# A change to a kernel

A Trainium2 kernel in raw Bass. Each change is traced through the code before it is run; then its result is given, and at the end why.

## The inputs

From the reference program:

~~~python
kernel_name = 'mk_sandwich_d2_jaxref_r8_55eb37'
~~~

The reference program's inputs, by name, type and shape:

~~~text
L0_attn_x: float32 [2, 1024, 256]
L0_attn_wq: float32 [256, 256]
L0_attn_wk: float32 [256, 64]
L0_attn_wv: float32 [256, 64]
L0_attn_wo: float32 [256, 256]
L0_ffn_W_fc: float32 [1024, 256]
L0_ffn_W_proj: float32 [256, 1024]
L1_attn_W_in: float32 [256, 1216]
L1_attn_W_out: float32 [512, 256]
L1_attn_dt_bias: float32 [64]
L1_attn_A_log: float32 [64]
L1_attn_D_param: float32 [64]
L1_attn_B_bias: float32 [64, 64]
L1_attn_C_bias: float32 [64, 64]
L1_attn_rope_freqs: float32 [64, 32]
L1_attn_norm_w: float32 [512]
L1_ffn_factors: float32 [8, 256, 256]
L1_ffn_bias: float32 [256]
~~~

## The kernel

This version passes the check below. Parts that the changes do not touch are left out, as marked.

~~~python
from contextlib import ExitStack
import numpy as np
import concourse.bass as bass
from concourse import mybir
F32 = mybir.dt.float32
BF16 = mybir.dt.bfloat16
ALU = mybir.AluOpType
ACT = mybir.ActivationFunctionType
AX = mybir.AxisListType.X
P = 128
BLOCKS = 4
ARENA = 43392
C = 256
KC = C // P
EPS_LN = 1e-5
H0, G0, D0, WIN = 16, 4, 16, 32
HPG = H0 // G0
SPLIT = 6 * D0
NEG = -1e30
QX_BANKS = ((0, 1, 2), (3, 6, 7))
MAX_BANKS = (0, 1, 5)
X_BANKS = (0, 1, 2, 3, 2, 3, 2, 3)
EPS_FF = float(np.finfo(np.float32).eps)
HID, GROUP = 1024, 64
HK = HID // P
HEADS, HD, NS = 64, 8, 64
DI = HEADS * HD
ROT = NS // 2
EPS_SS = 1e-6
Q = 64
PAIRS = HEADS // 2
ROUND = 1.5 * 2.0 ** 23
RANK = 8
ROOTS = ("att", "att_a", "ff_a", "att_b", "ff_b", "ffq_0", "ffo_0", "ss_0", "ffq_1", "ffo_1", "ss_1", "bc_0", "bc_1",
         "gq_0", "go_0", "rk_0", "gq_1", "go_1", "rk_1", "out_0", "out_1")
def attention_plan(NT):
    def pieces(i):
        n = i + 1
        if n <= 4:
            nh = 4 // n
            return [(h, nh, 0, n) for h in range(0, H0, nh)]
        nh = 4 // (n - 4)
        return [p for h in range(0, H0, nh) for p in [(q, 1, 0, 4) for q in range(h, h + nh)] + [(h, nh, 4, n - 4)]]
# ... lines 44 to 70 left out
def late_slot(step):
    _, _, j, g = step
    q = j * G0 + g
    if q == 31:
        return 8
    return q // 3 if q % 3 == 2 and q < 24 else None
class Arena:
    def __init__(self, region):
        self.region, self.used = region, 0
    def take(self, *shape, dt=F32, parts=P):
        n = int(np.prod(shape))
        words = n if dt == F32 else (n + 1) // 2
        flat = self.region[0:parts, self.used:self.used + words]
        self.used += words
        if dt != F32:
            flat = flat.bitcast(dt)
        assert self.used <= self.region.shape[1], self.used
        if len(shape) == 1:
            return flat
        names = "abcdef"[:len(shape)]
        return flat.rearrange(f"p ({' '.join(names)}) -> p {' '.join(names)}", **dict(zip(names, shape)))
def build(nc, x, wq, wk, wv, wo, w_fc, w_proj, w_in, w_out, dt_bias, a_log, d_param, b_bias, c_bias, freqs, norm_w,
          factors, bias, ident_d, cos_d, sin_d, masks_d, reset_d, pick_d, spread_d, steps_d, heads_d, out):
    NB, T, _ = x.shape
    NT = T // P
# ... lines 96 to 99 left out
    with ctx:
        def sb(name, shape, dt=F32):
            return ctx.enter_context(nc.sbuf_tensor(name, shape, dt))
        def sem(name):
            return ctx.enter_context(nc.semaphore(name))
        PS = ctx.enter_context(nc.psum_tensor("PS", [P, 8, 512], F32))
        def psb(bank, n=1):
            return PS[:, bank, :].bitcast(BF16)
# ... lines 108 to 127 left out
        X = sb("X", [P, NT, C])
        S = sb("S", [P, NT, C])
        XN = S
        XT = sb("XT", [P, KC, T])
# ... lines 132 to 142 left out
        def sb(name, shape, dt=F32):
            return arena.take(*shape[1:], dt=dt, parts=shape[0])
        QT = sb("QT", [SPLIT + 3, H0, T], BF16)
        KT = sb("KT", [SPLIT + 3, G0, T], BF16)
        V = sb("V", [P, NT, G0, 32])
        VW = sb("VW", [P, NT, G0, 32])
        spare_at = arena.used
        QK = sb("QK", [P, 2, 20, D0])
        RA = sb("RA", [P, 20, D0])
        RB = sb("RB", [P, 20, D0])
# ... lines 153 to 155 left out
        QX = sb("QX", [P, 2, 20, 6, D0], BF16)
        MB = sb("MB", [P, H0, 2])
        NM = sb("NM", [P, H0])
        NR = sb("NR", [P, H0])
        MX = sb("MX", [P, 3, H0], BF16)
        MS = sb("MS", [3 * H0, P], BF16)
        ML = sb("ML", [P, H0])
        PL = sb("PL", [P, H0 * WIN])
        PLE = sb("PLE", [P, H0 * WIN])
        PLT = sb("PLT", [P, H0 * WIN])
        PB = sb("PB", [P, 2 * G0, 512])
        OG = sb("OG", [P, 512])
        OL2 = sb("OL2", [P, 2, 512])
        RG = sb("RG", [P, 2, H0])
        AG = sb("AG", [P, C])
        AL = sb("AL", [P, C])
        AG2 = sb("AG2", [P, C])
        ATT = sb("ATT", [P, KC, P])
# ... lines 174 to 176 left out
        HQ = arena.take(HK, 512)
        RL = arena.take(2, 512)
        YF = arena.take(KC, 512)
# ... lines 180 to 182 left out
        w1T_d = nc.dram_tensor("w1T_scratch", (P, KC * HID), F32, kind="Internal").ap()
        w2T_d = nc.dram_tensor("w2T_scratch", (P, HK * C), F32, kind="Internal").ap()
# ... lines 185 to 189 left out
        FE = arena.take(3, 8, P, dt=BF16, parts=PAIRS)
# ... lines 191 to 195 left out
        XF = arena.take(NT, C)
        arena.used = attention_used
        TW = arena.take(2, 2048)
        TA = arena.take(2, 2048)
        TWB = arena.take(2, 2048, dt=BF16)
        TR = arena.take(1024, dt=BF16)
        TG = arena.take(2, 32)
        TGB = arena.take(2, 32, dt=BF16)
        TH = arena.take(2, 32)
# ... lines 205 to 207 left out
        XS = arena.take(NT, DI)
        XV = arena.take(4, T)
        XW = arena.take(NT, DI)
        ELT = arena.take(NT, HEADS)
        CD = arena.take(PAIRS, T // Q)
        MV = arena.take(PAIRS // 4, T, dt=BF16)
        shared = arena.used
        BCD = arena.take(NT, 3 * NS)
        DT = arena.take(NT, 2, HEADS)
        DTA = arena.take(NT, HEADS)
        DTE = arena.take(NT, HEADS)
        arena.used = shared + 4 * T
        BSQ = arena.take(NT, 2 * NS)
        BN = arena.take(NT, 2 * NS)
        CUM = arena.take(T)
        LH = arena.take(T)
        LRES = BSQ.rearrange("p t n -> p (t n)")
        LP = arena.take(3, T, dt=BF16)
        arena.used = shared + 10 * T
        ELH = arena.take(T)
        WH = arena.take(T)
        LQ = arena.take(3, T, dt=BF16)
        LCH = arena.take(PAIRS, T // Q)
        WT = arena.take(NT, HEADS)
        RST = LQ.rearrange("p q t -> p (q t)").bitcast(F32)[:, 0:T]
        LN, LS = WH, CUM
# ... lines 234 to 241 left out
        BT = arena.take(2, NT, P)
        DD = arena.take(2, T)
        SS = arena.take(2, 16, 16)
        YT = arena.take(NT, 4, HD)
        YC = arena.take(2, 512)
        MT = S[:].rearrange("p t c -> p (t c)").rearrange("p (r t) -> p r t", r=2)
        arena.used = max(arena.used, setup_used, prep_used)
        DEC = arena.take(2, 16, 16)
        UI = arena.take(4, 2, 2, HD, NT)
        US = arena.take(2, NT, 2, 2, HD, 2)
        assert ternary_used <= arena.used, (ternary_used, arena.used)
        NL = arena.take(HEADS, Q, dt=BF16)
        steps = arena.take(T, dt=BF16)
        FZ = arena.take(PAIRS, P, dt=BF16)
        small_at = arena.used
        NFZ = arena.take(PAIRS, P, dt=BF16)
# ... lines 258 to 266 left out
        FR = arena.take(2, ROT, parts=PAIRS)
        FP = arena.take(3, 2, ROT, dt=BF16, parts=PAIRS)
# ... lines 269 to 271 left out
        SZ = arena.take(2, DI)
        GT = arena.take(2, DI // P, P)
        GQ = arena.take(DI)
        parts_d = nc.dram_tensor("parts_scratch", (P, 4, T), BF16, kind="Internal").ap()
        sources_d = nc.dram_tensor("sources_scratch", (HEADS, 3, T), BF16, kind="Internal").ap()
        turns_d = nc.dram_tensor("turns_scratch", (PAIRS, 3, 8, P), BF16, kind="Internal").ap()
# ... lines 278 to 361 left out
        s_tk = sem("decays_transposed")
        s_tkc = sem("decays_by_token_ready")
        s_lps = sem("parts_stored")
        s_fe = sem("turn_rates_ready")
        s_fes = sem("turn_rates_stored")
        s_fz = sem("turn_weights_loaded")
        s_fzz = sem("turn_weights_zeroed")
        s_kw = sem("loop_constants_loaded")
        s_kc = sem("loop_constants_ready")
        s_nl = sem("decay_weights_loaded")
        s_mv0 = sem("first_rows_loaded")
        s_mv = sem("rows_loaded")
        s_prep = sem("token_factors_ready")
        s_zm = sem("phases_ready")
        s_nz = sem("negative_turn_weights_ready")
        s_t1 = sem("sines_ready")
        s_t2 = [sem("swapped_loaded_0"), sem("swapped_loaded_1")]
        s_pm = sem("products_ready")
        s_bb = sem("rotated_b_ready")
        s_bc = sem("rotated_ready")
        s_tb = sem("b_transposed")
# ... lines 383 to 390 left out
        s_d0 = sem("chunk_decays_spread")
        s_yt = sem("pair_out_t_ready")
        s_yc = sem("pair_out_t_copied")
        s_yi = sem("pair_out_ready")
# ... lines 395 to 407 left out
        NLOAD = 13
        NFIRST = 7
        NCONST = 2
        LAST = PAIRS // 4 - 1
        def at(b, n, back=0):
            return b * PAIRS + (max(n - back, -1) + 1 if isinstance(n, int) else n - back + 1)
        def rooted(b, name):
            return b * len(ROOTS) + ROOTS.index(name) + 1
        @block.sync
        def _(sp):
# ... lines 418 to 457 left out
            for b in range(NB):
                for i in range(NT):
                    sp.wait_ge(s_ms, b * NT + i + 1)
                    for j in range(3):
                        sp.dma_start(QT[SPLIT + j:SPLIT + j + 1, :, i * P:(i + 1) * P],
                                     MS[j * H0:(j + 1) * H0, :]).then_inc(s_mr, 16)
                    if b > 0 and i == 1:
                        sp.wait_ge(s_qxt, (b + 1) * NT)
                        sp.wait_ge(s_wts, 32)
# ... lines 467 to 485 left out
                low = parts_d[HEADS:].rearrange("(i q) a t -> (q a) i t", q=8)
                def load_rows(lo, hi, done):
                    for q in range(3):
                        sp.dma_start(MV[32 * q:32 * q + 32, lo:hi], cum[:, lo:hi]).then_inc(done, 16)
                    sp.dma_start(MV[96:128, lo:hi], low[:, lo:hi]).then_inc(done, 16)
                def swap(n, k):
                    sp.wait_ge(s_t1, at(b, n))
                    for q in range(4):
                        sp.dma_start(T2[32 * q:32 * q + 32, k % 2, :],
                                     T1[32 * (q ^ 1):32 * (q ^ 1) + 32, k % 2, :]).then_inc(s_t2[k % 2], 16)
                load_rows(0, 1, s_mv0)
                sp.wait_ge(s_lq, b + 1)
                sp.dma_start(sources_d, LQ[64:128]).then_inc(s_lqs, 16)
                swap(0, 0)
                sp.wait_ge(s_lqs, (b + 1) * 16)
                for a in range(3):
                    sp.dma_start(NL[64 + 16 * a:80 + 16 * a], sources_d[:, a].rearrange("h (k s) -> k h s", s=Q)
                                 ).then_inc(s_nl, 16)
                load_rows(1, PAIRS // 4, s_mv)
                swap(1, 1)
                def slots(it, last):
                    for k in range(4):
                        if not (last and k >= 2):
                            swap(it * 4 + k + 2, k)
                slots(0, False)
                with sp.Fori(1, LAST) as it:
                    slots(it, False)
                slots(LAST, True)
                if b + 1 < NB:
                    sp.wait_ge(s_gg, b * NT + 1)
                    sp.dma_start(XF, xv(b + 1)).then_inc(s_x, 16)
                result = out[b:b + 1].rearrange("o (t p) c -> p (o t) c", p=P)
                for g in range(2):
                    sp.wait_ge(s_res, 2 * b + g + 1)
# ... lines 520 to 525 left out
        def _(pool):
# ... lines 527 to 619 left out
            def root(b, name, dst, lo=0, hi=NT):
                pool.wait_ge(s_va, rooted(b, name))
                nc.gpsimd.tensor_tensor(dst[:, lo:hi], var[:, lo:hi], power[:, lo:hi], ALU.pow).then_inc(s_rt, 1)
            def attention_constants():
                nc.gpsimd.memset(KT[SPLIT:SPLIT + 3, :, :], 1.0)
                pool.drain()
                for vt in (V, VW):
                    nc.gpsimd.memset(vt[:, :, :, D0 + 1:], 0.0)
                    pool.drain()
                    nc.gpsimd.memset(vt[:, :, :, D0:D0 + 1], 1.0)
                    pool.drain()
                pool.drain().then_inc(s_one, 1)
            attention_constants()
            for b in range(NB):
# ... lines 634 to 668 left out
                for g in range(2):
                    root(b, f"bc_{g}", rstd, NT * g, NT * g + NT)
                def slots(it):
                    for k in range(4):
                        n, r = it * 4 + k, k % 2
                        pool.wait_ge(s_pm, at(b, n))
                        nc.gpsimd.tensor_tensor(PB1[:, r], PB1[:, r], PB2, ALU.add).then_inc(s_bb, 1)
                slots(0)
                with pool.Fori(1, LAST) as it:
# ... lines 678 to 686 left out
        def _(act):
            def transposed_input(b, block, lo=0, hi=NT):
                for i in range(lo, hi):
                    act.wait_ge(s_xtp, b * BLOCKS * NT + block * NT + i + 1)
                    nc.scalar.copy(XT[:, :, i * P:(i + 1) * P],
                                   PS[:, 6 + i % 2, 0:KC * P].rearrange("p (k t) -> p k t", k=KC)).then_inc(s_xt, 1)
# ... lines 693 to 717 left out
            for b in range(NB):
# ... lines 719 to 749 left out
                for step in plan:
# ... lines 751 to 769 left out
                    elif kind == "flush":
                        act.wait_ge(s_pv, b * nunits + sum(s[0] == "score" and s[1] <= i for s in plan))
                        act.wait_ge(s_ot, b * NT + i)
                        nc.scalar.copy(OG[:], PS[:, 4, :]).then_inc(s_og, 1)
# ... lines 774 to 784 left out
                for half in range(2):
# ... lines 786 to 806 left out
                    for j in range(2):
                        act.wait_ge(s_y, b * 4 + half * 2 + j + 1)
                        i = half * 4 + 2 * j
                        nc.scalar.copy(S[:, i:i + 2, :].rearrange("p t c -> p (t c)"), PS[:, (7, 5)[j], :]).then_inc(s_s, 2)
                def copy_x(i):
                    act.wait_ge(s_ix, b * NT + i + 1)
                    nc.scalar.copy(XS[:, i, :], PS[:, X_BANKS[i], :]).then_inc(s_xc, 1)
                def copy_bc(i):
                    act.wait_ge(s_bdt, b * NT + i + 1)
                    nc.scalar.copy(XV[:, :, i * P:(i + 1) * P],
                                   PS[:, 6 + i % 2, :].rearrange("p (k t) -> p k t", k=4)).then_inc(s_xv, 1)
# ... lines 818 to 832 left out
                for i in (2, 3):
                    copy_x(i)
                copy_x(4)
                act.wait_ge(s_cum, b + 1)
                nc.scalar.activation(LN[64:128], PS[64:128, 4:6, :].rearrange("p k t -> p (k t)"), ACT.Ln,
                                     scale=float(NS) ** -0.5).then_inc(s_ln, 1)
                copy_x(5)
                for i in range(4):
                    copy_bc(i)
# ... lines 842 to 849 left out
                nc.scalar.copy(WT, PS[:, 2, :].rearrange("p (t h) -> p t h", t=NT))
                nc.scalar.activation(CD, PS[:, 3, :].rearrange("p (r k) -> p r k", r=PAIRS), ACT.Exp).then_inc(s_tkc, 1)
                def sines(n, k):
                    act.wait_ge(s_zm, at(b, n))
                    act.wait_ge(s_pm, at(b, n, 2))
                    nc.scalar.activation(T1[:, k % 2], PS[:, 0:2, :].rearrange("p k t -> p (k t)"), ACT.Sin,
                                         scale=-6.283185).then_inc(s_t1, 1)
                def spread_decays(n, k):
                    act.wait_ge(s_ss, at(b, n, 2))
                    nc.scalar.copy(DEC[:, k % 2, :, 1:16],
                                   CD[:, bass.ds(n, 1), 0:15].to_broadcast([P, 16, 15])).then_inc(s_d0, 1)
                def turn_copy(n, k, half):
                    act.wait_ge(s_tb, at(b, n, 1) * 2 + 1 + half)
                    act.wait_ge(s_zc, at(b, n, 2))
                    nc.scalar.copy(BT[:, k % 2, 4 * half:4 * half + 4].rearrange("p t n -> p (t n)"),
                                   PS[:, 4, :]).then_inc(s_btc, 1)
                def decays(n, k):
                    act.wait_ge(s_dp, at(b, n))
                    act.wait_ge(s_mt, at(b, n, 2))
                    nc.scalar.activation(DD[:, k % 2], PS[:, 0:2, :].rearrange("p k t -> p (k t)"),
                                         ACT.Exp).then_inc(s_de, 1)
                def out_copy(n, k):
                    act.wait_ge(s_yt, at(b, n))
                    act.wait_ge(s_yi, at(b, n, 2))
                    nc.scalar.copy(YC[:, k % 2], PS[:, 6, :]).then_inc(s_yc, 1)
                def inputs(n, k):
                    act.wait_ge(s_zc, at(b, n, 3))
                    act.wait_ge(s_yt, at(b, n, 3))
                    m = k // 2 % 2
                    x = XS[:, :, bass.ds(n * 16, 32)].rearrange("p t (r h d) -> p t r h d", r=2, h=2)
                    for c in range(2):
                        for h in range(2):
                            q, t = slice(64 * c, 64 * c + 64), slice(64 * h, 64 * h + 64)
                            nc.scalar.copy(UI[t, 2 * m:2 * m + 2, c, h].rearrange("p r d t -> p t r d"), x[q, :, :, h])
                    w = XW[:, :, bass.ds(n * 16, 32)].rearrange("p t (e d) -> p t e d", d=HD)
                    for c in range(2):
                        q = slice(64 * c, 64 * c + 64)
                        last = nc.scalar.copy(US[q, m, :, :, :, :, c].rearrange("p t r h d -> p t (r h) d"), w[q])
                    last.then_inc(s_u, 2)
                def slots(it, first, last):
                    for k in range(4):
                        n = it * 4 + k
                        spread_decays(n, k)
                        if not (last and k >= 2):
                            sines(n + 2, k)
                        turn_copy(n, k, 0)
                        if not (first and k == 0):
                            out_copy(n - 1, k + 3)
                        decays(n, k)
                        turn_copy(n, k, 1)
                        if k % 2 == 1 and not (last and k == 3):
                            inputs(n + 1, k + 1)
                sines(0, 0)
                copy_bc(NT - 1)
                for i in (6, 7):
                    copy_x(i)
                sines(1, 1)
                act.wait_ge(s_prep, b + 1)
                inputs(0, 0)
                slots(0, True, False)
                with act.Fori(1, LAST) as it:
                    slots(it, False, False)
                slots(LAST, False, True)
                out_copy(PAIRS - 1, 1)
                for i in range(NT + 2):
                    if i < NT:
                        act.wait_ge(s_zp, b * NT + i + 1)
# ... lines 917 to 932 left out
        def _(dve):
            def moments(src, lo=0, hi=NT, arrived=None):
                for i in range(lo, hi):
                    if arrived is not None:
                        dve.wait_ge(s_s, arrived + i + 1)
                    nc.vector.bn_stats(bst[:, i, :], src[:, i, :])
                dve.drain()
                for i in range(lo, hi):
                    nc.vector.bn_aggr(mv[:, i, :], bst[:, i, :])
                dve.drain()
            def root():
                dve.drain().then_inc(s_va, 1)
            def variance(lo=0, hi=NT):
                nc.vector.tensor_scalar(var[:, lo:hi], mv[:, lo:hi, 1], EPS_LN, None, ALU.add)
                root()
            def scaled_variance(lo, hi):
                w = slice(lo, hi)
                nc.vector.tensor_tensor(var[:, w], rstd[:, w], rstd[:, w], ALU.mult)
                dve.drain()
                nc.vector.tensor_tensor(var[:, w], var[:, w], mv[:, w, 1], ALU.mult)
                dve.drain()
                nc.vector.tensor_scalar(var[:, w], var[:, w], EPS_LN, None, ALU.add)
                root()
            def normalized(b, name, X=X, lo=0, hi=NT):
                dve.wait_ge(s_rt, rooted(b, name))
                for i in range(lo, hi):
                    nc.vector.tensor_scalar(XN[:, i, :], X[:, i, :], mv[:, i, 0:1], rstd[:, i:i + 1], ALU.subtract,
                                            ALU.mult).then_inc(s_xn, 1)
            def added(b, name, block, lo, hi, rms=False):
                w = slice(lo, hi)
                dve.wait_ge(s_rt, rooted(b, name))
                if rms:
                    nc.vector.tensor_tensor(coef[:, w], coef[:, w], rstd[:, w], ALU.mult)
                    dve.drain()
                for i in range(lo, hi):
                    nc.vector.scalar_tensor_tensor(X[:, i, :], S[:, i, :], coef[:, i:i + 1], X[:, i, :], ALU.mult, ALU.add)
                nc.vector.tensor_tensor(mcoef[:, block, w], mv[:, w, 0], coef[:, w], ALU.mult)
                dve.drain()
            def attention_norms(b, lo, hi, g):
                moments(S, lo, hi, b * BLOCKS * NT)
                variance(lo, hi)
                added(b, f"att_{g}", 0, lo, hi)
                moments(X, lo, hi)
                variance(lo, hi)
                normalized(b, f"ff_{g}", X, lo, hi)
            for b in range(NB):
# ... lines 979 to 1006 left out
                for step in plan:
# ... lines 1008 to 1041 left out
                    elif kind == "out1":
# ... lines 1043 to 1057 left out
                        dve.wait_ge(s_att, b * NT + i)
                        nc.vector.tensor_tensor(AG2[:], AG[:], AL[:], ALU.add).then_inc(s_at, 1)
                        if i == NT - 2:
                            dve.wait_ge(s_xr, b * 16)
                            attention_norms(b, 0, NT - 2, "a")
                attention_norms(b, NT - 2, NT, "b")
                for u in range(2 * HK):
                    if b == 0 and u == HK:
                        dve.wait_ge(s_fac, 32)
                        nc.vector.tensor_reduce(fsum[:], fac.rearrange("p k r e -> p k e r"), AX, ALU.add).then_inc(s_fs, 1)
                    dve.wait_ge(s_rl, b * 16 + u + 1)
                    nc.vector.tensor_tensor(hT[:, u % HK, (u // HK) * 512:(u // HK + 1) * 512], RL[:, u % 2],
                                            RL[:, u % 2], ALU.mult).then_inc(s_hh, 1)
                def step_inputs(g):
                    w = slice(4 * g, 4 * g + 4)
                    dve.wait_ge(s_inc, b * NT + 4 * g + 4)
                    nc.vector.tensor_tensor(DTA[:, w], BCD[:, w, 2 * NS:], dtb[:].unsqueeze(1).to_broadcast([P, 4, HEADS]),
                                            ALU.add).then_inc(s_ab, 1)
                def squares(g):
                    w = slice(4 * g, 4 * g + 4)
                    nc.vector.tensor_tensor(BSQ[:, w], BCD[:, w, 0:2 * NS], BCD[:, w, 0:2 * NS], ALU.mult)
                def bc_mean_square(g):
                    w, v = slice(4 * g, 4 * g + 4), slice(NT * g, NT * g + NT)
                    dve.drain()
                    nc.vector.tensor_reduce(var[:, v], BSQ[:, w].rearrange("p t (w n) -> p (t w) n", w=2), AX, ALU.add)
                    dve.drain()
                    nc.vector.tensor_scalar(var[:, v], var[:, v], 1.0 / NS, EPS_SS, ALU.mult, ALU.add)
                    root()
                def bc_normalized(g):
                    w, v = slice(4 * g, 4 * g + 4), slice(NT * g, NT * g + NT)
                    dve.wait_ge(s_rt, rooted(b, f"bc_{g}"))
                    nc.vector.tensor_tensor(BN[:, w].rearrange("p t (w n) -> p t w n", w=2),
                                            BCD[:, w, 0:2 * NS].rearrange("p t (w n) -> p t w n", w=2),
                                            rstd[:, v].rearrange("p (t w) -> p t w", w=2).unsqueeze(3).to_broadcast([P, 4, 2, NS]),
                                            ALU.mult).then_inc(s_bd, 1)
                def steps_twice(g):
                    w = slice(4 * g, 4 * g + 4)
                    for c in range(2):
                        last = nc.vector.scalar_tensor_tensor(DT[:, w, c], DTA[:, w], 1e-30, DTE[:, w], ALU.max, ALU.add)
                    last.then_inc(s_dt, 1)
                for half in range(2):
                    lo, hi = 4 * half, 4 * half + 4
                    dve.wait_ge(s_qs, b * 2 + half + 1)
                    nc.vector.tensor_scalar(var[:, lo:hi], PS[:, 4, lo:hi], 1.0 / HID, EPS_FF, ALU.mult, ALU.add)
                    root()
                    moments(S, lo, hi, b * BLOCKS * NT + NT)
# ... lines 1104 to 1122 left out
                dve.wait_ge(s_rst, (b + 1) * 16)
                nc.vector.tensor_tensor_scan(CUM, RST, PS[:, 4:6, :].rearrange("p k t -> p (k t)"), 0.0, ALU.mult, ALU.add).then_inc(s_cum, 1)
                dve.drain()
                nc.vector.tensor_scalar(LH, CUM, rate[:], None, ALU.mult).then_inc(s_sc, 1)
# ... lines 1127 to 1151 left out
                def weighted(lo, hi):
                    dve.wait_ge(s_xc, b * NT + hi)
                    return nc.vector.tensor_tensor(XW[:, lo:hi].rearrange("p t (h d) -> p (t h) d", d=HD),
                                                   XS[:, lo:hi].rearrange("p t (h d) -> p (t h) d", d=HD),
                                                   WT[:, lo:hi].rearrange("p t h -> p (t h)").unsqueeze(2).to_broadcast(
                                                       [P, (hi - lo) * HEADS, HD]), ALU.mult)
                dve.wait_ge(s_tkc, b + 1)
                weighted(0, 6)
                def products(n, k):
                    dve.wait_ge(s_t2[k % 2], b * PAIRS * 32 + (n - k % 2) * 32 + 64)
                    dve.wait_ge(s_g, at(b, n, 2))
                    dve.wait_ge(s_bb, at(b, n, 1))
                    dve.wait_ge(s_bc, at(b, n, 1))
                    dve.wait_ge(s_yt, at(b, n, 2))
                    g = lambda j: rows[:, j, bass.ds(n, 1)]
                    nc.vector.scalar_tensor_tensor(PB1[:, k % 2], XV[:, 0], g(0), T1[:, k % 2], ALU.add, ALU.mult)
                    nc.vector.scalar_tensor_tensor(PB2, XV[:, 1], g(1), T2[:, k % 2], ALU.add, ALU.mult)
                    nc.vector.scalar_tensor_tensor(PC1[:, k % 2], XV[:, 2], g(2), T1[:, k % 2], ALU.add, ALU.mult)
                    nc.vector.scalar_tensor_tensor(PC2, XV[:, 3], g(3), T2[:, k % 2], ALU.add, ALU.mult).then_inc(s_pm, 1)
                def rotated_c(n, k):
                    dve.wait_ge(s_pm, at(b, n))
                    nc.vector.tensor_tensor(PC1[:, k % 2], PC1[:, k % 2], PC2, ALU.add).then_inc(s_bc, 1)
                def mixing(n, k):
                    dve.wait_ge(s_g, at(b, n))
                    dve.wait_ge(s_de, at(b, n))
                    dve.wait_ge(s_yt, at(b, n, 2))
                    nc.vector.tensor_tensor(MT[:, k % 2].rearrange("p (k t) -> p k t", k=2), PS[:, 2:4, :],
                                            DD[:, k % 2].rearrange("p (k t) -> p k t", k=2), ALU.mult).then_inc(s_mt, 1)
                    dve.wait_ge(s_zc, at(b, n))
                    dve.wait_ge(s_d0, at(b, n))
                    nc.vector.tensor_tensor_scan(SS[:, k % 2].rearrange("p e k -> p (e k)"),
                                                 DEC[:, k % 2].rearrange("p e k -> p (e k)"),
                                                 PS[:, 5, 15:271], 0.0, ALU.mult, ALU.add).then_inc(s_ss, 1)
                def pair_outputs(n):
                    dve.wait_ge(s_yi, at(b, n + 1))
                    e = ELT[:, :, bass.ds(n * 2, 4)].unsqueeze(3).to_broadcast([P, NT, 4, HD])
                    y = PS[:, 7, :].rearrange("p (y t e d) -> p y t e d", y=2, t=NT, d=HD)
                    own = XS[:, :, bass.ds(n * 16, 32)].rearrange("p t (e d) -> p t e d", d=HD)
                    d = dpar[:, bass.ds(n * 2, 4)].unsqueeze(1).unsqueeze(3).to_broadcast([P, NT, 4, HD])
                    nc.vector.tensor_tensor(YT, y[:, 0], e, ALU.mult)
                    nc.vector.tensor_tensor(own, own, d, ALU.mult)
                    dve.drain()
                    nc.vector.tensor_tensor(YT, YT, y[:, 1], ALU.add)
                    dve.drain()
                    nc.vector.tensor_tensor(own, own, YT, ALU.add).then_inc(s_yd, 2)
                def slots(it, first, last):
                    for k in range(4):
                        n = it * 4 + k
                        if first and k == 0:
                            dve.wait_ge(s_xv, (b + 1) * NT)
                        products(n, k)
                        if first and k == 0:
                            weighted(6, NT).then_inc(s_prep, 1)
                        else:
                            mixing(n - 1, k + 3)
                        rotated_c(n, k)
                        if k % 2 == 1 and not (first and k == 1):
                            pair_outputs(n - 3)
                slots(0, True, False)
                with dve.Fori(1, LAST) as it:
                    slots(it, False, False)
                slots(LAST, False, True)
                mixing(PAIRS - 1, 3)
                pair_outputs(PAIRS - 2)
                def gate(i):
                    dve.wait_ge(s_sz, b * NT + i + 1)
                    nc.vector.tensor_tensor(XS[:, i, :], XS[:, i, :], SZ[:, i % 2], ALU.mult).then_inc(s_gg, 1)
                def gated_mean_square(lo, hi):
                    dve.wait_ge(s_sq, b * NT + hi)
                    nc.vector.tensor_scalar(var[:, lo:hi], gs[:, lo:hi], 1.0 / DI, EPS_SS, ALU.mult, ALU.add)
                    root()
                def rank_out(lo, hi):
                    for i in range(lo, hi):
                        dve.wait_ge(s_f, b * NT + i + 1)
                        nc.vector.scalar_tensor_tensor(S[:, i, :], PS[:, i % 4, 0:C], RANK ** -0.5, bias_s[:],
                                                       ALU.mult, ALU.add).then_inc(s_s, 1)
                    dve.drain()
                def result(g, lo, hi):
                    added(b, f"out_{g}", 3, lo, hi)
                    nc.vector.tensor_tensor(mcoef[:, 0:2, lo:hi], mcoef[:, 0:2, lo:hi], mcoef[:, 2:4, lo:hi], ALU.add)
                    dve.drain()
                    nc.vector.tensor_tensor(carried[:, lo:hi], mcoef[:, 0, lo:hi], mcoef[:, 1, lo:hi], ALU.add)
                    dve.drain()
                    for i in range(lo, hi):
                        last = nc.vector.tensor_scalar(X[:, i, :], X[:, i, :], carried[:, i:i + 1], None, ALU.subtract)
                    last.then_inc(s_res, 1)
# ... lines 1238 to 1268 left out
        def _(pe):
# ... lines 1270 to 1294 left out
            def transpose_input(b, block, lo=0, hi=NT):
                for i in range(lo, hi):
                    if block in (1, 2) and i == 1:
                        pe.wait_ge(s_s, b * BLOCKS * NT + block * NT)
                    pe.wait_ge(s_xn, b * BLOCKS * NT + block * NT + i + 1)
                    pe.wait_ge(s_xt, b * BLOCKS * NT + block * NT + max(i - 1, 0))
                    for k in range(KC):
                        last = tr(PS[:, 6 + i % 2, k * P:(k + 1) * P], XN[:, i, k * P:(k + 1) * P], ident[:])
                    last.then_inc(s_xtp, 1)
            def transposed(b, block, hi=NT):
                pe.wait_ge(s_xt, b * BLOCKS * NT + block * NT + hi)
            for b in range(NB):
# ... lines 1307 to 1337 left out
                def out_products(n):
                    i, j = units[n * G0][1:3]
                    if j == 0:
                        pe.wait_ge(s_og, b * NT + i)
                    for g in range(G0):
                        v = n * G0 + g
                        pe.wait_ge(s_p, b * nunits + v + 1)
                        mm(PS[32 * g:32 * g + 32, 4, :], V[:, j, g, :], PB[:, v % (2 * G0), :], start=j == 0, stop=j == i,
                           tile_position=(0, 32 * g), skip_group_check=True).then_inc(s_pv, 1)
# ... lines 1347 to 1471 left out
                def project_steps(i):
                    pe.wait_ge(s_inc, b * NT + max(i - 1, 0))
                    for c in range(KC):
                        last = mm(PS[:, 2 + i % 2, 0:3 * NS], XT[:, c, i * P:(i + 1) * P], w_in_s[:, c, 2 * DI:],
                                  start=c == 0, stop=c == KC - 1)
                    last.then_inc(s_in, 1)
                def project_x(i):
                    if i == 2:
                        pe.wait_ge(s_inc, (b + 1) * NT)
                    if i > 3:
                        pe.wait_ge(s_xc, b * NT + i - 1)
                    for c in range(KC):
                        last = mm(PS[:, X_BANKS[i], :], XT[:, c, i * P:(i + 1) * P], w_in_s[:, c, DI:2 * DI], start=c == 0,
                                  stop=c == KC - 1)
                    last.then_inc(s_ix, 1)
                def expand(i):
                    pe.wait_ge(s_bd, 2 * b + i // 4 + 1)
                    pe.wait_ge(s_xv, b * NT + max(i - 1, 0))
                    for k in range(4):
                        v = BN[:, i].rearrange("p (w i two) -> p w two i", w=2, two=2)[:, k // 2, k % 2]
                        for q in range(4):
                            last = mm(PS[32 * q:32 * q + 32, 6 + i % 2, k * P:(k + 1) * P], v,
                                      nident[:] if k % 2 == 1 and q % 2 == 0 else ident[:],
                                      start=True, stop=True, tile_position=(0, 32 * q))
                    last.then_inc(s_bdt, 1)
# ... lines 1497 to 1522 left out
                flat = lambda a: a.rearrange("r o c -> r (o c)")
                def phases(it, k):
                    n = it * 4 + k
                    pe.wait_ge(s_de, at(b, n, 3))
                    for half in range(2):
                        z, turns = PS[:, half, :], flat(MV[0:96, bass.ds(it, 1), half * 512:(half + 1) * 512])
                        mm(z, flat(FZ[0:96, bass.ds(n, 1), :]), turns, start=True, stop=False)
                        mm(z, whole[:, 0], ones_r, start=False, stop=False)
                        mm(z, whole[:, 1], ones_r, start=False, stop=False)
                        last = mm(z, flat(NFZ[0:96, bass.ds(n, 1), :]), turns, start=False, stop=True)
                    last.then_inc(s_zm, 1)
                def decay_args(it, k, ahead):
                    n = it * 4 + k
                    if ahead:
                        pe.wait_ge(s_t1, at(b, n + 2))
                    pe.wait_ge(s_de, at(b, n, 1))
                    for half in range(2):
                        t = slice(half * 512, (half + 1) * 512)
                        mm(PS[:, half, :], NL[0:112, bass.ds(n * 2, 2), :].rearrange("r h s -> r (h s)"), steps[0:112, t],
                           start=True, stop=False)
                        last = mm(PS[:, half, :], heads[:, k, :], flat(MV[:, bass.ds(it, 1), t]), start=False, stop=True)
                    last.then_inc(s_dp, 1)
                def turn(n, k, half):
                    r = k % 2
                    if half == 0:
                        pe.wait_ge(s_bb, at(b, n))
                    pe.wait_ge(s_btc, at(b, n, 1) * 2 + half)
                    for i in range(4 * half, 4 * half + 4):
                        last = tr(PS[:, 4, (i % 4) * P:(i % 4 + 1) * P], PB1[:, r, i * P:(i + 1) * P], ident[:])
                    last.then_inc(s_tb, 1)
                def gram(n, k, half):
                    r = k % 2
                    if half == 0:
                        pe.wait_ge(s_w, 16 * NLOAD)
                        pe.wait_ge(s_bc, at(b, n))
                        pe.wait_ge(s_mt, at(b, n, 1))
                    for i in range(4 * half, 4 * half + 4):
                        for h in range(2):
                            for c in range(2):
                                t = slice(i * P + 64 * c, i * P + 64 * c + 64)
                                q = slice(64 * h, 64 * h + 64)
                                last = mm(PS[q, 2 + half, (i % 4) * P + 64 * c:(i % 4) * P + 64 * c + 64],
                                          PB1[q, r, t], PC1[q, r, t], start=True, stop=True, tile_position=(64 * h, 64 * h))
                    if half == 1:
                        last.then_inc(s_g, 1)
                def chunk_sums(n, k):
                    pe.wait_ge(s_btc, at(b, n) * 2)
                    pe.wait_ge(s_u, at(b, n))
                    pe.wait_ge(s_ss, at(b, n, 1))
                    m, r = k // 2 % 2, k % 2
                    for i in range(NT):
                        for h in range(2):
                            w = 2 if i < NT - 1 else 1
                            to = PS[64 * h:64 * h + 64, 5, 16:272].rearrange("p (e k) -> p e k", k=16)
                            last = mm(to[:, 8 * h:8 * h + 8, 2 * i:2 * i + w], BT[:, r, i, 64 * h:64 * h + 64],
                                      US[:, m, i, r, h, :, 0:w], start=True, stop=True, tile_position=(0, 64 * h))
                    last.then_inc(s_zc, 1)
                def outputs(n, k):
                    r, slot = k % 2, k % 4
                    pe.wait_ge(s_ss, at(b, n))
                    pe.wait_ge(s_u, at(b, n))
                    pe.wait_ge(s_yc, at(b, n, 1))
                    states = SS[:, r].rearrange("p e k -> p (e k)").rearrange("p (j k) -> p k j", k=8)
                    each = PC1[:, r].rearrange("p (c k t) -> p k c t", c=2, k=8)
                    for i in range(NT):
                        g, o = i // 2, i % 2 * P
                        mm(PS[32 * g:32 * g + 32, 6, o:o + P].rearrange("p (c t) -> p c t", c=2), states[:, i], each[:, i],
                           start=True, stop=True, tile_position=(0, 32 * g))
                    each = MT[:, r].rearrange("p (c k t) -> p k c t", c=2, k=8)
                    for i in range(NT):
                        g, o = i // 2, i % 2 * P
                        own = UI[:, slot, i % 2].rearrange("p h d t -> p (h d t)").rearrange("p (j t) -> p t j", t=4)
                        last = mm(PS[32 * g:32 * g + 32, 6, 256 + o:256 + o + P].rearrange("p (c t) -> p c t", c=2),
                                  own[:, g], each[:, i], start=True, stop=True, tile_position=(0, 32 * g))
                    last.then_inc(s_yt, 1)
                def turn_outputs(n, k):
                    r = k % 2
                    pe.wait_ge(s_yc, at(b, n))
                    if r == 0:
                        pe.wait_ge(s_yd, at(b, n, 1))
                    for q in range(4):
                        o = q % 2
                        for c in range(2):
                            k = q // 2 * 2 + c
                            to = PS[64 * o:64 * o + 64, 7, k * P:(k + 1) * P].rearrange("p (g r e) -> p g r e", g=4, r=2)
                            last = mm(to[:, :, r, :], YC[:, r, q * P + 64 * c:q * P + 64 * c + 64], pick[:, c, :],
                                      start=True, stop=True, tile_position=(0, 64 * o))
                    last.then_inc(s_yi, 1)
                def slots(it, first, last_):
                    for k in range(4):
                        n = it * 4 + k
                        if not (first and k == 0):
                            outputs(n - 1, k + 3)
                        turn(n, k, 0)
                        decay_args(it, k, not (last_ and k >= 2))
                        gram(n, k, 0)
                        turn(n, k, 1)
                        gram(n, k, 1)
                        chunk_sums(n, k)
                        if first and k == 1:
                            pe.wait_ge(s_mv, (b + 1) * 4 * 16)
                        if k == 0:
                            phases(it, 3)
                        elif not last_:
                            phases(it + 1, k - 1)
                        if not (first and k == 0):
                            turn_outputs(n - 1, k + 3)
                pe.wait_ge(s_nz, 1)
                pe.wait_ge(s_fz, 13 * 16)
                pe.wait_ge(s_fzz, 2)
                pe.wait_ge(s_kc, 1)
                pe.wait_ge(s_mv0, (b + 1) * 4 * 16)
                phases(0, 0)
                expand(NT - 1)
                for i in (6, 7):
                    if i == 6:
                        pe.wait_ge(s_tkc, b + 1)
                    project_x(i)
                for k in (1, 2):
                    pe.wait_ge(s_t1, b * PAIRS + k)
                    phases(0, k)
                pe.wait_ge(s_xv, (b + 1) * NT)
                pe.wait_ge(s_nl, (b + 1) * 3 * 16)
                slots(0, True, False)
                with pe.Fori(1, LAST) as it:
                    slots(it, False, False)
                slots(LAST, False, True)
                outputs(PAIRS - 1, 3)
                turn_outputs(PAIRS - 1, 3)
                pe.wait_ge(s_yd, (b + 1) * PAIRS)
                for i in range(NT + 2):
                    if i < NT:
                        pe.wait_ge(s_sz, b * NT + max(i - 1, 0))
                        for c in range(KC):
# ... lines 1657 to 1682 left out
def constants(T):
# ... lines 1684 to 1690 left out
    masks = np.concatenate([
        np.where(r[None, :] > r[:, None], NEG, 0.0),
        np.where(r[:, None] > r[None, :], NEG, 0.0),
        np.tile(np.where(np.arange(WIN)[None, :] > (r % WIN)[:, None], NEG, 0.0), (1, H0)),
# ... lines 1695 to 1709 left out
_INS = ["L0_attn_x", "L0_attn_wq", "L0_attn_wk", "L0_attn_wv", "L0_attn_wo", "L0_ffn_W_fc", "L0_ffn_W_proj",
        "L1_attn_W_in", "L1_attn_W_out", "L1_attn_dt_bias", "L1_attn_A_log", "L1_attn_D_param", "L1_attn_B_bias",
        "L1_attn_C_bias", "L1_attn_rope_freqs", "L1_attn_norm_w", "L1_ffn_factors", "L1_ffn_bias"]
_CONSTANTS = ["ident", "cos", "sin", "masks", "reset", "pick", "spread", "steps", "heads"]
def kernel(**inputs):
# ... lines 1715 to 1717 left out
    from concourse.bass_utils import run_bass_kernel_spmd as _run
    nc = _bacc.Bacc("TRN2", target_bir_lowering=False, num_devices=1, dynamic_dma_scratch_size=1024)
    made = constants(inputs["L0_attn_x"].shape[1])
    arrays, args = {}, []
    for name in _INS + _CONSTANTS:
        a = _np.ascontiguousarray(inputs[name] if name in _INS else made[name])
        arrays[f"in_{name}_dram"] = a
        args.append(nc.dram_tensor(f"in_{name}_dram", a.shape, _mybir.dt.from_np(a.dtype), kind="ExternalInput").ap())
    shape = inputs["L0_attn_x"].shape
    args.append(nc.dram_tensor("out_0_dram", shape, _mybir.dt.float32, kind="ExternalOutput").ap())
# ... lines 1728 to 1731 left out
~~~

## The check

Each version is built for the chip and then run in the instruction-level simulator with its race detector on. The run must end, and the outputs must be finite and agree with the reference within bounds. A version can fail by a data race, a semaphore race, a deadlock, NaN or inf, wrong values, a read of memory that it has not written, or a refusal by the build. The simulator fills memory that was never written with NaN and refuses most reads of bytes that still belong to an earlier tile.

## Change 1, to the kernel above

~~~diff
--- before.py
+++ after.py
@@ -370,6 +370,7 @@
         s_kc = sem("loop_constants_ready")
         s_nl = sem("decay_weights_loaded")
         s_mv0 = sem("first_rows_loaded")
+        s_mv1 = sem("second_rows_loaded")
         s_mv = sem("rows_loaded")
         s_prep = sem("token_factors_ready")
         s_zm = sem("phases_ready")
@@ -501,13 +502,15 @@
                 for a in range(3):
                     sp.dma_start(NL[64 + 16 * a:80 + 16 * a], sources_d[:, a].rearrange("h (k s) -> k h s", s=Q)
                                  ).then_inc(s_nl, 16)
-                load_rows(1, PAIRS // 4, s_mv)
                 swap(1, 1)
-                def slots(it, last):
+                load_rows(1, 2, s_mv1)
+                def slots(it, last, first=False):
                     for k in range(4):
                         if not (last and k >= 2):
                             swap(it * 4 + k + 2, k)
-                slots(0, False)
+                        if first and k < 3:
+                            load_rows(2 * k + 2, 2 * k + 4, s_mv)
+                slots(0, False, True)
                 with sp.Fori(1, LAST) as it:
                     slots(it, False)
                 slots(LAST, True)
@@ -901,9 +904,9 @@
                             inputs(n + 1, k + 1)
                 sines(0, 0)
                 copy_bc(NT - 1)
-                for i in (6, 7):
-                    copy_x(i)
+                copy_x(6)
                 sines(1, 1)
+                copy_x(7)
                 act.wait_ge(s_prep, b + 1)
                 inputs(0, 0)
                 slots(0, True, False)
@@ -1162,10 +1165,10 @@
                     dve.wait_ge(s_g, at(b, n, 2))
                     dve.wait_ge(s_bb, at(b, n, 1))
                     dve.wait_ge(s_bc, at(b, n, 1))
-                    dve.wait_ge(s_yt, at(b, n, 2))
                     g = lambda j: rows[:, j, bass.ds(n, 1)]
                     nc.vector.scalar_tensor_tensor(PB1[:, k % 2], XV[:, 0], g(0), T1[:, k % 2], ALU.add, ALU.mult)
                     nc.vector.scalar_tensor_tensor(PB2, XV[:, 1], g(1), T2[:, k % 2], ALU.add, ALU.mult)
+                    dve.wait_ge(s_yt, at(b, n, 2))
                     nc.vector.scalar_tensor_tensor(PC1[:, k % 2], XV[:, 2], g(2), T1[:, k % 2], ALU.add, ALU.mult)
                     nc.vector.scalar_tensor_tensor(PC2, XV[:, 3], g(3), T2[:, k % 2], ALU.add, ALU.mult).then_inc(s_pm, 1)
                 def rotated_c(n, k):
@@ -1182,16 +1185,17 @@
                     nc.vector.tensor_tensor_scan(SS[:, k % 2].rearrange("p e k -> p (e k)"),
                                                  DEC[:, k % 2].rearrange("p e k -> p (e k)"),
                                                  PS[:, 5, 15:271], 0.0, ALU.mult, ALU.add).then_inc(s_ss, 1)
-                def pair_outputs(n):
+                def add_carried(n):
                     dve.wait_ge(s_yi, at(b, n + 1))
                     e = ELT[:, :, bass.ds(n * 2, 4)].unsqueeze(3).to_broadcast([P, NT, 4, HD])
                     y = PS[:, 7, :].rearrange("p (y t e d) -> p y t e d", y=2, t=NT, d=HD)
+                    nc.vector.tensor_tensor(YT, y[:, 0], e, ALU.mult)
+                    dve.drain()
+                    nc.vector.tensor_tensor(YT, YT, y[:, 1], ALU.add)
+                def add_direct(n):
                     own = XS[:, :, bass.ds(n * 16, 32)].rearrange("p t (e d) -> p t e d", d=HD)
                     d = dpar[:, bass.ds(n * 2, 4)].unsqueeze(1).unsqueeze(3).to_broadcast([P, NT, 4, HD])
-                    nc.vector.tensor_tensor(YT, y[:, 0], e, ALU.mult)
                     nc.vector.tensor_tensor(own, own, d, ALU.mult)
-                    dve.drain()
-                    nc.vector.tensor_tensor(YT, YT, y[:, 1], ALU.add)
                     dve.drain()
                     nc.vector.tensor_tensor(own, own, YT, ALU.add).then_inc(s_yd, 2)
                 def slots(it, first, last):
@@ -1204,15 +1208,18 @@
                             weighted(6, NT).then_inc(s_prep, 1)
                         else:
                             mixing(n - 1, k + 3)
+                        if k % 2 == 1 and not (first and k == 1):
+                            add_carried(n - 3)
                         rotated_c(n, k)
                         if k % 2 == 1 and not (first and k == 1):
-                            pair_outputs(n - 3)
+                            add_direct(n - 3)
                 slots(0, True, False)
                 with dve.Fori(1, LAST) as it:
                     slots(it, False, False)
                 slots(LAST, False, True)
                 mixing(PAIRS - 1, 3)
-                pair_outputs(PAIRS - 2)
+                add_carried(PAIRS - 2)
+                add_direct(PAIRS - 2)
                 def gate(i):
                     dve.wait_ge(s_sz, b * NT + i + 1)
                     nc.vector.tensor_tensor(XS[:, i, :], XS[:, i, :], SZ[:, i % 2], ALU.mult).then_inc(s_gg, 1)
@@ -1615,18 +1622,18 @@
                             outputs(n - 1, k + 3)
                         turn(n, k, 0)
                         decay_args(it, k, not (last_ and k >= 2))
+                        turn(n, k, 1)
                         gram(n, k, 0)
-                        turn(n, k, 1)
                         gram(n, k, 1)
+                        if not (first and k == 0):
+                            turn_outputs(n - 1, k + 3)
                         chunk_sums(n, k)
                         if first and k == 1:
-                            pe.wait_ge(s_mv, (b + 1) * 4 * 16)
+                            pe.wait_ge(s_mv1, (b + 1) * 4 * 16)
                         if k == 0:
                             phases(it, 3)
                         elif not last_:
                             phases(it + 1, k - 1)
-                        if not (first and k == 0):
-                            turn_outputs(n - 1, k + 3)
                 pe.wait_ge(s_nz, 1)
                 pe.wait_ge(s_fz, 13 * 16)
                 pe.wait_ge(s_fzz, 2)
@@ -1634,16 +1641,17 @@
                 pe.wait_ge(s_mv0, (b + 1) * 4 * 16)
                 phases(0, 0)
                 expand(NT - 1)
-                for i in (6, 7):
-                    if i == 6:
-                        pe.wait_ge(s_tkc, b + 1)
-                    project_x(i)
-                for k in (1, 2):
-                    pe.wait_ge(s_t1, b * PAIRS + k)
-                    phases(0, k)
+                pe.wait_ge(s_tkc, b + 1)
+                project_x(6)
+                pe.wait_ge(s_t1, b * PAIRS + 1)
+                phases(0, 1)
+                project_x(7)
+                pe.wait_ge(s_t1, b * PAIRS + 2)
+                phases(0, 2)
                 pe.wait_ge(s_xv, (b + 1) * NT)
                 pe.wait_ge(s_nl, (b + 1) * 3 * 16)
                 slots(0, True, False)
+                pe.wait_ge(s_mv, (b + 1) * 12 * 16)
                 with pe.Fori(1, LAST) as it:
                     slots(it, False, False)
                 slots(LAST, False, True)
~~~

### Trace

1. The hunks in order.
   - New semaphore `s_mv1`.
   - SP: `swap(1, 1)` comes first, then `load_rows(1, 2, s_mv1)`. In `slots(0)` rows 2..7 of `MV` load in three pieces on `s_mv`.
   - ACT: `sines(1, 1)` moves between `copy_x(6)` and `copy_x(7)`.
   - DVE: the `s_yt` wait in `products` moves below the writes of `PB1` and `PB2`.
   - DVE: `pair_outputs` splits into `add_carried` (bank 7, `YT`) and `add_direct` (`XS`, `s_yd`). `rotated_c` sits between them in the slots; the tail calls both.
   - PE slot: `turn(n,k,1)` goes before both grams, `turn_outputs` before `chunk_sums`, and the wait becomes `s_mv1`.
   - PE prologue: `project_x(6)`, `phases(0,1)`, `project_x(7)`, `phases(0,2)`. A wait `s_mv >= (b+1)*12*16` follows `slots(0)`.

2. Counts for `MV`. `PAIRS // 4` is 8. Row 0 is on `s_mv0` and row 1 on `s_mv1`: four DMAs, 64 per batch. For k = 0, 1, 2 the ranges are 2:4, 4:6, 6:8: twelve DMAs, 192 per batch. Both waits ask for the full sum, so no partial DMA count satisfies them, as the Trainium skill's DMA page requires (only the full increments mean landed data).

3. Does any read of `MV` precede its row? In `slots(0)`, `decay_args(0, k)` and `phases(0, 3)` read row 0. `phases(1, 0..2)` at k = 1, 2, 3 read row 1, behind `s_mv1`. In the loop, it = 1 reads rows 1 and 2, and it = 6 reads rows 6 and 7, behind `s_mv`. The last trip reads row 7. Rows 2 to 7, still loading during `slots(0)`, are disjoint from rows 0 and 1. In the next batch the new loads come after that batch's prologue, when the old readers have finished. Closed.

4. Can SP now block PE? `swap(1,1)` needs `s_t1` of b*32+2, from `sines(1,1)`, which needs `phases(0,1)` and no row 1. `load_rows(1,2)` follows. `swap(2,0)` needs `sines(2)`, fed by `phases(0,2)` and `products(0)`. `swap(3,1)` needs `phases(0,3)` from PE slot 0. `swap(4,2)` needs `phases(1,0)`, which needs `s_mv1` but not `s_mv`. So the 6:8 load is issued before anything needs `s_mv`. The `NL` DMAs still precede `swap(1,1)`. No cycle.

5. The prologue on ACT and PE. PE: `s_tkc`, `project_x(6)` into bank 2 (waits `s_xc` b*8+5), `s_t1` b*32+1, `phases(0,1)` into banks 0 and 1, then `project_x(7)` into bank 3 (waits `s_xc` b*8+6). Copies 0..5 precede `sines(0,0)` on ACT, so both `s_xc` values arrive. The earlier `WT`/`CD` reads of banks 2 and 3 are closed by `s_tkc`. ACT: `copy_x(6)` needs `s_ix` b*8+7, `sines(1,1)` needs `s_zm` b*32+2, and `copy_x(7)` needs `s_ix` b*8+8, exactly PE's order. `phases(0,2)` waits for `s_t1` b*32+2 before overwriting banks 0 and 1. `weighted(6, NT)` still waits for all eight copies, and `s_prep` follows it.

6. Does writing `PB1[:, k % 2]` before the `s_yt` wait race? Its readers for n-2 are the turns, the grams and the Pool add. `s_g` at n-2 is raised by the last matmul of `gram` half 1. In the new PE order both turns of n-2 precede it, and the PSUM page of the Trainium skill states that matmuls start and complete in program order. `s_bb` at n-1 covers Pool's reads of `PB2`. `outputs` reads `SS`, `PC1`, `MT` and `UI`, not `PB1` or `PB2`. The write of `PC1` remains below the `s_yt` wait. Closed.

7. `turn(n,k,1)` before `gram(n,k,0)`: bank 4 is guarded by `s_btc` at (b*32+n)*2+1, from `turn_copy(n,k,0)`. On ACT, that copy follows `sines(n+2)`, whose `phases` ran in PE slot n-1 (k=0 gives n+3 of its own slot, and the other k likewise). It also needs `products(n)` and `s_zc` of n-2. None needs the gram of n. `turn` uses `ident`, already used by earlier transposes; `pick` uses do not move ahead of the `s_w` wait of slot 0. No block.

8. `turn_outputs(n-1)` before `chunk_sums(n)`. It needs `s_yc` of n-1: ACT `out_copy(n-1)` in slot n sits before `decays(n)` and after `turn_copy(n,k,0)`, so it needs nothing from `chunk_sums(n)`. For even n-1 it also waits for `s_yd` of b*32+n-1. At n = 1 that is b*32, already true. At n = 3 it is b*32+2, from `add_direct(0)` in DVE slot 3. Before that, DVE runs `products(3)`, `mixing(2)` (needs `s_zc` of 2, PE slot 2), `add_carried(0)` (needs `s_yi` of 1, PE slot 2) and `rotated_c(3)`. At n = 31 it is b*32+30, from `add_direct(28)`; the same chain holds. No cycle through `chunk_sums(n)`.

9. Could `add_carried(n-3)` ahead of `rotated_c(n)` deadlock, since `gram(n)` waits for `s_bc`? It waits for `s_yi` of n-2, raised in PE slot n-1 before `chunk_sums(n-1)`. `mixing(n-1)`, just before it on DVE, already waited for that chunk sum. So the value is present by then.

10. Data in the split. `YT` is multiplied, drained, then added to `y[:, 1]`. `add_direct` multiplies `own`, drains, then reads `own` and `YT`. That drain covers both producers, also in the tail, where no `rotated_c` lies between. The next `YT` write waits for `s_yi` of a pair whose even `turn_outputs` waited for the prior `s_yd`, so its old reader is complete. Each instruction still takes at most one PSUM input, in fp32.

11. Bank 7: PE's next even write waits for `s_yd`, which is raised after both bank 7 reads and a drain. The odd write follows the even one. ACT's earlier reads of `XS` for the pair in `inputs` are behind `s_u`, `chunk_sums` and `s_yi`, so the in-place `own` write is ordered through the `add_carried` wait. `YC` reuse is guarded by `s_yi` at n-2.

12. The omitted SP, Pool and PE lines might use `s_mv`, but the diff shows one consumer, and no printed line contradicts the counts. One extra semaphore is small growth. The riskiest new access is the early `PB1` write, closed by `dve.wait_ge(s_g, at(b, n, 2))` after PE's turns. The riskiest wait is `s_yd` in the moved `turn_outputs`, closed by step 8. The forecast is a pass.

Verdict before the run: it passes the check (chance of passing: 90 in 100).

### Result

The version passed the check. It also gave the right result on a Trainium2 chip.

## Why change 1 passed

A near version failed with a semaphore race:

~~~text
SemaphoreRace: PE (I-10015) waits for semaphore $195 rows_loaded >= 64, which can be met by SP (I-156) (incremented it to 16), SP (I-157) (incremented it to 32), SP (I-158) (incremented it to 48), SP (I-159) (incremented it to 64) and also by SP (I-174) (incremented it to 144), SP (I-175) (incremented it to 160), SP (I-176) (incremented it to 176), SP (I-177) (incremented it to 192): on hardware the wait may pass after either.
~~~

From that version to this one:

~~~diff
--- before.py
+++ after.py
@@ -371,4 +371,5 @@
         s_nl = sem("decay_weights_loaded")
         s_mv0 = sem("first_rows_loaded")
+        s_mv1 = sem("second_rows_loaded")
         s_mv = sem("rows_loaded")
         s_prep = sem("token_factors_ready")
@@ -503,5 +504,5 @@
                                  ).then_inc(s_nl, 16)
                 swap(1, 1)
-                load_rows(1, 2, s_mv)
+                load_rows(1, 2, s_mv1)
                 def slots(it, last, first=False):
                     for k in range(4):
@@ -1629,5 +1630,5 @@
                         chunk_sums(n, k)
                         if first and k == 1:
-                            pe.wait_ge(s_mv, b * 16 * 16 + 4 * 16)
+                            pe.wait_ge(s_mv1, (b + 1) * 4 * 16)
                         if k == 0:
                             phases(it, 3)
@@ -1651,5 +1652,5 @@
                 pe.wait_ge(s_nl, (b + 1) * 3 * 16)
                 slots(0, True, False)
-                pe.wait_ge(s_mv, (b + 1) * 16 * 16)
+                pe.wait_ge(s_mv, (b + 1) * 12 * 16)
                 with pe.Fori(1, LAST) as it:
                     slots(it, False, False)
~~~

Rows 2 to 7 of `MV` now load while PE already works, so the easiest place to break was the wait for row 1. The early `phases(1, 0)` needs row 1 only, while the first two of the three later calls `load_rows(2 * k + 2, 2 * k + 4, s_mv)` may be in flight; the third follows `swap(4, 2)`, which itself needs `phases(1, 0)`.

The lines that keep it right are `load_rows(1, 2, s_mv1)` and `pe.wait_ge(s_mv1, (b + 1) * 4 * 16)`. In a batch only four DMAs raise `s_mv1`, by 64 in all, so the wait asks for the full sum. The other twelve raise `s_mv` by 192, and `pe.wait_ge(s_mv, (b + 1) * 12 * 16)` asks for all of it before the loop.

The near version put all sixteen DMAs on `s_mv` and waited for 64 of 256. The message says `rows_loaded >= 64` can be met by I-156 to I-159 and also by I-174 to I-177. The first four are likely the row 1 load, and the others likely a later piece.

The rule comes from the message and from the Trainium skill's DMA page: DMAs finish independently, and increments from two in flight on one semaphore can fill a partial count before the wanted data has landed. That stale read was not run here.

The trace in hindsight. Step 2 decided it: 64 and 192 are full sums on separate semaphores, though step 12 named the early `PB1` write as the riskiest access.

Step 3 is false in "the new loads come after that batch's prologue". The row 1 load follows only `swap(1, 1)`, which needs `sines(1, 1)` and so `phases(0, 1)`; `project_x(7)` and `phases(0, 2)` may still be pending. The finding survives, since PE has by then left the previous batch's loop.

Step 5 rested on left-out lines for copies 0 and 1, and step 12 for other users of `s_mv`. The pass and the correct chip result settle these doubts only for the runs made: no race was reported on `PB1`, bank 7 or `YT`, and the moved `turn_outputs` did not deadlock.

To carry over. When one DMA load is split so that a consumer can start after its first part, check that every increment a wait does not count is ordered after that wait or after the increments it counts; a part awaited early needs a semaphore of its own when a later part is ordered after neither.
